# Graph message passing followed by a top-two mixture-of-experts feed-forward layer

A Trainium2 kernel in raw Bass, and a series of changes to it. Each change is traced through the code, then its result is given.

Stage A takes 8 steps of 8 graphs: the tensor engine computes messages, router logits and segment ranks, the scalar engine copies and normalizes, the vector engine computes statistics and routing, and GpSimd takes inverse roots and scatters rows to DRAM by expert pair. Each of these four engines runs a `step(j)` loop from -2 to `STEPS + 1` at its own pace, and counting semaphores are all that orders one engine against another. Stage B walks up to 91 tiles of 128 rows through an 8-slot ring, with both experts' weights split into float16 high and low halves. PSUM is eight fixed banks which the stages reuse. Small tables (`experts`, `tiles_used`, `tile_row`), announced by `tab_ready`, and weights, announced by `weights_ready`, join the two stages.

## The inputs

The reference program's inputs, by name, type and shape:

~~~text
x: float32 [64, 128, 128]
adj: int32 [64, 128, 128]
L0_gnn_W_msg: float32 [128, 128]
L0_gnn_W_upd: float32 [128, 128]
L0_gnn_bias: float32 [128]
L0_ffn_Wr: float32 [128, 8]
L0_ffn_br: float32 [8]
L0_ffn_ln_g: float32 [8, 128]
L0_ffn_ln_b: float32 [8, 128]
L0_ffn_W1: float32 [8, 128, 512]
L0_ffn_b1: float32 [8, 512]
L0_ffn_W2: float32 [8, 512, 128]
L0_ffn_b2: float32 [8, 128]
~~~

## The kernel

This version passes the check below. Parts that the changes do not touch are left out, as marked.

~~~python
import numpy as np
import concourse.bass as bass
from concourse import mybir
from contextlib import ExitStack
F32, F16, BF16, I32 = mybir.dt.float32, mybir.dt.float16, mybir.dt.bfloat16, mybir.dt.int32
ALU = mybir.AluOpType
ACT = mybir.ActivationFunctionType
AX = mybir.AxisListType
P = 128
B, N, D = 64, 128, 128
E, H = 8, 512
C = H // P
TOKENS = B * N
EPS = 1e-5
G = 8
HG = G // 2
STEPS = B // G
PAIRS = [(a, b) for a in range(E) for b in range(a + 1, E)]
NP = len(PAIRS)
SEG = TOKENS + P
PAD_SEG = NP * SEG
TILES = TOKENS // P + NP - 1
RING = 8
MU, RS, WA, WB, TOK, ROW = D, D + 1, D + 2, D + 3, D + 4, D + 8
BIG = -3.0e38
class Done:
    def __init__(self, engine, sem):
        self.engine, self.sem, self.base, self.n = engine, sem, 0, 0
    def __call__(self, instruction):
        instruction.then_inc(self.sem, 1)
        self.n += 1
        return self.base + self.n
    def wait(self, mark):
        self.engine.wait_ge(self.sem, mark)
    def rebase(self, base):
        self.base, self.n = base, 0
def moe_gnn(nc, x, adj, W_msg, W_upd, bias, Wr, br, ln_g, ln_b, W1, b1, W2, b2, out):
    ctx = ExitStack()
    with ctx:
        def sb(name, shape, dt):
            return ctx.enter_context(nc.sbuf_tensor(name, shape, dt))
        def sem(name):
            return ctx.enter_context(nc.semaphore(name))
        rows = nc.dram_tensor("rows", (PAD_SEG + P, ROW), F32, kind="Internal").ap()
# ... lines 45 to 78 left out
        b2t = sb("b2t", [P, E, D], F16)
        b2hi32 = sb("b2hi32", [2, E, D], F32)
        halfsel = sb("halfsel", [2, 1], F32)
        ones2 = sb("ones2", [P, P], F16)
        b1s = sb("b1s", [P, C, E], F32)
        gsc = sb("gsc", [P, E], F32)
        amax = sb("amax", [P, 4], F32)
        amax_all = sb("amax_all", [P, 4], F32)
        amw = sb("amw", [P, E], F32)
        sc = sb("sc", [P, 16], F32)
        X = sb("X", [P, 3, G, D], F32)
        ADJ = sb("ADJ", [P, 2, G, N], I32)
        AF = sb("AF", [P, 2, G, N], F32)
        XN = sb("XN", [P, 2, G, D], F32)
        XNT = sb("XNT", [P, 2, HG * P], F32)
        UH = sb("UH", [P, G, 2 * D + 1], F32)
        T = sb("T", [P, 2, HG, D], F32)
        SR = sb("SR", [P, 4, G, ROW], F32)
        XT = sb("XT", [P, G, D], F32)
        XTT = sb("XTT", [P, 2, HG * P], F32)
# ... lines 99 to 109 left out
        L = sb("L", [P, 4, G, E], F32)
# ... lines 111 to 126 left out
        R = sb("R", [P, RING, ROW], F32)
# ... lines 128 to 135 left out
        bank = [ctx.enter_context(nc.psum_tensor(f"bank{i}", [P, 512], F32)) for i in range(8)]
# ... lines 137 to 171 left out
        N_GNN_W = 8
        N_FFN_W = 3
        def wait_alone(eng, semaphore, value):
            eng.wait_ge(semaphore, value)
            eng.sem_inc(passed, 1)
        def live(j, lag, n):
            return not isinstance(j, int) or 0 <= j - lag < n
        def late(j, k):
            return not isinstance(j, int) or j - k >= 0
        def stage_a(step):
            for j in range(-2, STEPS + 2):
                step(j)
        def group(n):
            return 0 <= n < STEPS
        UH_BANK = (2, 0, 1, 2)
        def messages_of(g):
            return bank[3 + g // 3][:, g % 3 * (D + 1):(g % 3 + 1) * (D + 1)]
        B_FIRST = RING
        B_LAST = B_FIRST + (TILES - 3 - B_FIRST) // RING * RING
        def near(t, th, q, k):
            return t + k, th + (q + k) // RING, (q + k) % RING
        B_BLOCK = RING // 2
        B_SURE = TOKENS // P // RING * RING
        BLOCKS = list(range(B_SURE, B_LAST + 1, B_BLOCK))
        def needed(eng, t):
            used = nc.values_load(tiles_used[0:1, 0:1], engines=[eng.engine], min_val=0, max_val=TILES,
                                  skip_runtime_bounds_check_because="TILES is the most tiles that there can be")
            return eng.If(used > t - 3)
        def stage_b(eng, step, last, rebase=None):
            for t in range(B_FIRST):
                step(t, t // RING, t % RING)
            with eng.Fori(B_FIRST // RING, B_SURE // RING) as i:
                if rebase:
                    rebase(i)
                for q in range(RING):
                    step(RING * i + q, i, q)
            with eng.Fori(B_SURE // RING, B_LAST // RING) as i:
                if rebase:
                    rebase(i)
                for first in range(0, RING, B_BLOCK):
                    with needed(eng, RING * i + first):
                        for q in range(first, first + B_BLOCK):
                            step(RING * i + q, i, q)
            if rebase:
                rebase(B_LAST // RING)
            with needed(eng, B_LAST):
                for t in range(B_LAST, last):
                    step(t, t // RING, t % RING)
        def pad_tails(eng, first, last):
            eng.wait_ge(fill_ready, 1)
            for p in range(first, last, 4):
                ends = nc.values_load_multi_w_load_instructions(
                    fill[0:1, p:p + 4], engines=[eng.engine], min_val=0, max_val=PAD_SEG - P,
                    skip_runtime_bounds_check_because="a segment holds all tokens and a tile more")[1]
                for at in ends:
                    eng.dma_start(rows[bass.ds(at, P), :], padrow[:, :]).then_inc(padded, 16)
        def load_experts(eng, t, n):
            return nc.values_load_multi_w_load_instructions(
                experts[0:1, bass.ds(t, 1), 0:n].rearrange("o t f -> o (t f)"), engines=[eng.engine], min_val=0,
                max_val=E - 1, skip_runtime_bounds_check_because="an expert's index times 0 or 1")[1]
        @block.sync
        def _(sp):
            for n in range(STEPS):
                if n >= 3:
                    sp.wait_ge(x2_ready, 2 * (n - 2))
                sp.dma_start(X[:, n % 3], x[n * G:(n + 1) * G].rearrange("g n f -> n g f"))\
                    .then_inc(x_in[n % 3], 16)
                if n >= 2:
                    sp.wait_ge(adj_f32, n - 1)
                sp.dma_start(ADJ[:, n % 2], adj[n * G:(n + 1) * G].rearrange("g n f -> n g f"))\
                    .then_inc(adj_in[n % 2], 16)
            sp.wait_ge(consts, N_CONSTS)
            sp.dma_start(rows[PAD_SEG:PAD_SEG + P, :], padrow[:, :]).then_inc(padded, 16)
            pad_tails(sp, 0, NP // 2 // 4 * 4)
            for r in range(4):
                sp.wait_ge(scattered[r], 16 * G * len(range(r, STEPS, 4)))
            sp.wait_ge(padded, 16 * (NP + 1))
            sp.wait_ge(tab_ready, 8)
            def load_rows(t, th, q):
                at = nc.values_load(tile_row[0:1, bass.ds(t, 1)], engines=[sp.engine], min_val=0, max_val=PAD_SEG,
                                    skip_runtime_bounds_check_because="a segment's row or that of the padding")
                if late(t, RING):
                    wait_alone(sp, stored[q], 16 * th)
                sp.dma_start(R[:, q], rows[bass.ds(at, P), :]).then_inc(r_in[q], 16)
            def step(t, th, q):
                if live(t, -3, TILES):
                    load_rows(*near(t, th, q, 3))
            for t in range(3):
                load_rows(t, 0, t)
            stage_b(sp, step, TILES)
            def all_stored(tiles):
                for q in range(min(RING, tiles)):
                    sp.wait_ge(stored[q], 16 * len(range(q, tiles, RING)))
            all_stored(B_SURE - 2)
            for t in BLOCKS:
                with needed(sp, t):
                    all_stored(TILES if t == B_LAST else t + B_BLOCK - 2)
        @block.gpsimd
        def _(pool):
            n = [0]
            def const(instruction):
                instruction.then_inc(consts, 1)
                n[0] += 1
            def settle():
                pool.wait_ge(consts, n[0])
            const(pool.memset(ident[:], 0.0))
            const(pool.memset(nhalf[:], -0.5))
# ... lines 279 to 286 left out
            def deviations(n):
                pool.wait_ge(ve1_ready, 2 * (n + 1))
                if n >= 1:
                    pool.wait_ge(xn_ready, G * n)
                pool.tensor_tensor(r1[:], ve1[:], nhalf[:, 0:G], ALU.pow).then_inc(r1_ready, 1)
                pool.wait_ge(r1_ready, 2 * n + 1)
                pool.tensor_tensor(nm1[:, 1], nm1[:, 0], r1[:], ALU.mult).then_inc(r1_ready, 1)
# ... lines 294 to 326 left out
            def scatter(n, graphs):
                if graphs[0] == 0:
                    pool.wait_ge(pos_ready, n + 1)
                for g in graphs:
                    pool.indirect_dma_start(rows[:, :], bass.IndirectOffsetOnAxis(ap=pos[:, n % 2, g:g + 1], axis=0),
                                            SR[:, n % 4, g, :], None).then_inc(scattered[n % 4], 16)
            def step(j):
                if group(j):
                    pool.wait_ge(ve2_ready, 3 * (j + 1))
                    if j >= 1:
                        pool.wait_ge(r2_used, j)
                        pool.wait_ge(xt_ready, G * j)
                    pool.tensor_tensor(r2[:, 0], ve2[:, 0], nhalf[:, 0:G], ALU.pow).then_inc(r2_ready, 1)
                    pool.wait_ge(r2_ready, 3 * j + 1)
                    pool.tensor_tensor(nm2[:, 1], nm2[:, 0], r2[:, 0], ALU.mult).then_inc(r2_ready, 1)
                    pool.tensor_tensor(r2[:, 1], ve2[:, 1], nhalf[:, 0:G], ALU.pow).then_inc(r2_ready, 1)
                if group(j - 2):
                    scatter(j - 2, range(HG))
                if group(j + 2) and j + 2 > 0:
                    deviations(j + 2)
                if group(j - 2):
                    scatter(j - 2, range(HG, G))
                if j == 0:
                    pool.wait_ge(amax_in, 1)
                    pool.partition_all_reduce(amax_all[:], amax[:], P, RMAX).then_inc(amax_out, 1)
            stage_a(step)
            def normal(t, th, q):
                wait_alone(pool, r_in[q], 16 * (th + 1))
                if late(t, 2):
                    wait_alone(pool, xtb_done, t - 1)
                pool.tensor_scalar(xs[:, q % 2], R[:, q, 0:D], R[:, q, MU:MU + 1], R[:, q, RS:RS + 1], ALU.subtract,
                                   ALU.mult).then_inc(xs_ready, 1)
            def store(t, th, q):
                wait_alone(pool, o_ready, t + 1)
                pool.indirect_dma_start(
                    out[:, :], bass.IndirectOffsetOnAxis(ap=R[:, q, TOK:TOK + 1].bitcast(I32), axis=0),
                    o[:, q, :], None, bounds_check=TOKENS - 1, oob_is_err=False).then_inc(stored[q], 16)
            def tile(t, th, q):
                if isinstance(t, int) and t == 0:
                    for s in range(3):
                        normal(s, 0, s)
                if live(t, -3, TILES):
                    normal(*near(t, th, q, 3))
                if live(t, 2, TILES):
                    store(*near(t, th, q, -2))
            stage_b(pool, tile, TILES + 2)
        @block.scalar
        def _(act):
# ... lines 375 to 377 left out
            for g in range(2):
                act.dma_start(bias_rows[:, g, :], bias.rearrange("(o d) -> o d", o=1).partition_broadcast(3))\
                    .then_inc(gnn_w, 16)
            act.dma_start(wr[:], Wr).then_inc(gnn_w, 16)
            act.dma_start(brb[:], br.rearrange("(o e) -> o e", o=1).partition_broadcast(P)).then_inc(gnn_w, 16)
            act.dma_start(b2row[:], b2.rearrange("(o e) d -> o e d", o=1).partition_broadcast(2)).then_inc(gnn_w, 16)
            act.wait_ge(consts, N_EARLY)
            nc.scalar.activation(warm[:], nhalf[:, 0:1], ACT.Exp)
            act.dma_start(small_rows[0:E, :], ln_g).then_inc(ffn_w, 16)
            act.dma_start(small_rows[E:2 * E, :], ln_b).then_inc(ffn_w, 16)
            act.dma_start(small_rows[2 * E:, :], b1.rearrange("e (c p) -> (e c) p", p=P)).then_inc(ffn_w, 16)
            act.dma_start(w1f[:], W1.rearrange("e d h -> d e h")).then_inc(w1_in, 16)
            for e in range(2):
                act.dma_start(w2f[:, e * 4:(e + 1) * 4], W2[e * 4:(e + 1) * 4].rearrange("e (c p) d -> p e c d", p=P))\
                    .then_inc(w2_in, 16)
            def step(j):
                m = j + 1
                if group(m):
                    for h in range(2):
                        act.wait_ge(xnt_done, 2 * m + h + 1)
                        nc.scalar.activation(XNT[:, h], bank[h][:], ACT.Copy).then_inc(xnt_ready, 1)
                for k in range(2 * (j - 1), min(2 * j, E + 2 * C)) if j >= 1 else ():
                    c = k % C
                    if k == 0:
                        act.wait_ge(scales_ready, 1)
                    if k < E:
                        nc.scalar.activation(w1f[:, k], w1f[:, k], ACT.Copy, scale=gsc[:, k:k + 1])\
                            .then_inc(w1_scaled, 1)
                    elif k < E + C:
                        nc.scalar.activation(w2h[c][:], w2f[:, :, c], ACT.Copy, scale=sc[:, 4:5])\
                            .then_inc(high_ready, 1)
                    else:
                        act.wait_ge(w1_scaled, E)
                        nc.scalar.activation(w1h[c][:], w1f[:, :, c * P:(c + 1) * P], ACT.Copy).then_inc(high_ready, 1)
                if group(m):
                    for k in range(4):
                        act.wait_ge(uh_done, 4 * m + k + 1)
                        if m >= 1:
                            act.wait_ge(msg_used, G * m)
                        nc.scalar.activation(UH[:, 2 * k:2 * k + 2, 0:2 * D],
                                             bank[UH_BANK[k]][:].rearrange("p (g d) -> p g d", g=2), ACT.Copy)\
                            .then_inc(uh_ready, 1)
                if group(j + 2):
                    n = j + 2
                    act.wait_ge(adj_in[n % 2], 16 * (n // 2 + 1))
                    if n >= 2:
                        act.wait_ge(msg_done, 3 * (n - 1))
                    nc.scalar.activation(AF[:, n % 2], ADJ[:, n % 2], ACT.Copy).then_inc(adj_f32, 1)
                if group(j):
                    act.wait_ge(r2_ready, 3 * j + 2)
                    if j >= 1:
                        act.wait_ge(xt_done, 2 * j)
                    for g in range(G):
                        nc.scalar.activation(XT[:, g], SR[:, j % 4, g, 0:D], ACT.Identity, bias=nm2[:, 1, g:g + 1],
                                             scale=r2[:, 0, g:g + 1]).then_inc(xt_ready, 1)
                if group(j - 1):
                    act.wait_ge(gap_ready, j)
                    nc.scalar.activation(rt[:, 7], rt[:, 6], ACT.Exp).then_inc(ex_ready, 1)
                if group(j):
                    for h in range(2):
                        act.wait_ge(xt_done, 2 * j + h + 1)
                        nc.scalar.activation(XTT[:, h], bank[h][:], ACT.Copy).then_inc(xtt_ready, 1)
                if group(j + 2):
                    act.wait_ge(r1_ready, 2 * (n + 1))
                    if n >= 2:
                        act.wait_ge(xnt_done, 2 * (n - 1))
                    for g in range(G):
                        nc.scalar.activation(XN[:, n % 2, g], X[:, n % 3, g], ACT.Identity, bias=nm1[:, 1, g:g + 1],
                                             scale=r1[:, g:g + 1]).then_inc(xn_ready, 1)
            stage_a(step)
            nc.scalar.activation(warm[:], nhalf[:, 0:1], ACT.Gelu)
            pad_tails(act, NP // 2 // 4 * 4, NP)
            def tile(t, th, q):
                def high(t, q):
                    act.wait_ge(xtb_done, t + 1)
                    nc.scalar.activation(xh[:, q], bank[6 + q % 2][:, 0:P], ACT.Copy).then_inc(xh_ready, 1)
                def gelu(t, q, k, ex):
                    u = 2 * t + k
                    z = 2 * (q % 2) + k
                    wait_alone(act, z_done, u + 1)
                    for c in range(C):
                        nc.scalar.activation(gl[:, z, c * P:(c + 1) * P], bank[z][:, c * P:(c + 1) * P], ACT.Gelu,
                                             bias=b1c[c][:, bass.ds(ex, 1)], scale=sc[:, 2:3])\
                            .then_inc(g_ready, 1)
                if isinstance(t, int) and t == 0:
                    act.wait_ge(weights_ready, 1 + 2 * C)
                    act.wait_ge(tab_ready, 8)
                    high(0, 0)
                if live(t, -1, TILES):
                    high(t + 1, (q + 1) % RING)
                if live(t, 0, TILES):
                    ex = load_experts(act, t, 2)
                    for c in range(C):
                        for k in range(2):
                            act.lower_ap(b1c[c][:, bass.ds(ex[k], 1)])
                    gelu(t, q, 0, ex[0])
                if live(t, 0, TILES):
                    gelu(t, q, 1, ex[1])
            stage_b(act, tile, TILES)
        @block.tensor
        def _(pe):
            mm = nc.tensor.matmul
            pe.wait_ge(consts, N_EARLY)
            def small_columns():
                ns = 2 * E + E * C
                pe.wait_ge(ffn_w, 16 * N_FFN_W)
                nc.tensor.transpose(bank[7][:, 0:ns], small_rows[:, :], ident[0:ns, 0:ns]).then_inc(setup_pe, 1)
            def beta_products():
                pe.wait_ge(cols_ready, 1)
                pe.wait_ge(w1_in, 16)
                for e in range(E):
                    for c in range(C):
                        mm(bank[7][:, c * E + e:c * E + e + 1], w1f[:, e, c * P:(c + 1) * P],
                           small_cols[:, E + e:E + e + 1], start=True, stop=True).then_inc(setup_pe, 1)
            def messages(m):
                if m >= 1:
                    pe.wait_ge(uh_ready, 4 * m)
                for h in range(2):
                    pe.wait_ge(xn_ready, G * m + HG * (h + 1))
                    for g in range(HG):
                        last = nc.tensor.transpose(bank[h][:, g * P:(g + 1) * P], XN[:, m % 2, h * HG + g, :], ident[:])
                    last.then_inc(xnt_done, 1)
                if m == 0:
                    pe.wait_ge(gnn_w, 16 * N_GNN_W)
                    pe.wait_ge(bias_ready, 1)
                for k in range(4):
                    pe.wait_ge(xnt_ready, 2 * m + k // 2 + 1)
                    if k == 3:
                        pe.wait_ge(uh_ready, 4 * m + 1)
                    to = bank[UH_BANK[k]]
                    for g in range(2):
                        at = (2 * k + g) % HG * P
                        mm(to[:, g * 2 * D:(g + 1) * 2 * D], XNT[:, k // 2, at:at + P], wgnn[:], start=(g == 0),
                           stop=False)
                    mm(to[:].rearrange("p (g d) -> p g d", g=2)[:, :, 0:D], ones_b[0:3, :], bias3[:], start=False,
                       stop=True).then_inc(uh_done, 1)
                pe.wait_ge(adj_f32, m + 1)
                if m >= 1:
                    pe.wait_ge(msg_used, G * m)
                for g in range(G):
                    pe.wait_ge(uh_ready, 4 * m + g // 2 + 1)
                    last = mm(messages_of(g), AF[:, m % 2, g, :], UH[:, g, D:], start=True, stop=True)
                    if g % 3 == 2 or g == G - 1:
                        last.then_inc(msg_done, 1)
            def logits(j):
                for h in range(2):
                    pe.wait_ge(xt_ready, G * j + HG * (h + 1))
                    if h == 0:
                        pe.wait_ge(uh_ready, 4 * min(j + 2, STEPS))
                        if j == STEPS - 1:
                            pe.wait_ge(xtt_ready, 2 * j)
                    for g in range(HG):
                        last = nc.tensor.transpose(bank[h][:, g * P:(g + 1) * P], XT[:, h * HG + g, :], ident[:])
                    last.then_inc(xt_done, 1)
                for h in range(2):
                    pe.wait_ge(xtt_ready, 2 * j + h + 1)
                    if j >= 1:
                        pe.wait_ge(lg_used, j)
                    for g in range(HG):
                        gg = h * HG + g
                        last = mm(bank[6][:, gg * E:(gg + 1) * E], XTT[:, h, g * P:(g + 1) * P], wr[:],
                                  start=True, stop=True)
                    last.then_inc(lg_done, 1)
            def ranks(n):
                pe.wait_ge(oh_ready, n + 1)
                if n >= 1:
                    pe.wait_ge(pos_ready, n)
                mm(bank[7][:, 0:G * NP], tri[:], oh[:].rearrange("p g n -> p (g n)"), start=True, stop=False)
                for k in range(1, G):
                    mm(bank[7][:, k * NP:G * NP], ones_b[:], oh[:, 0:G - k].rearrange("p g n -> p (g n)"),
                       start=False, stop=False)
                mm(bank[7][:, 0:G * NP].rearrange("p (g n) -> p g n", g=G), ones_b[:],
                   carry[:].unsqueeze(1).to_broadcast([P, G, NP]), start=False, stop=True).then_inc(rank_done, 1)
            def totals():
                pe.wait_ge(oh_ready, STEPS)
                pe.wait_ge(lg_used, STEPS)
                for g in range(G):
                    mm(bank[6][:, 0:NP], ones_b[:], oh[:, g], start=(g == 0), stop=False)
                mm(bank[6][:, 0:NP], ones_b[:], carry[:], start=False, stop=True).then_inc(total_done, 1)
            def step(j):
                if j == STEPS + 1:
                    totals()
                if group(j - 2):
                    ranks(j - 2)
                if group(j - 1):
                    logits(j - 1)
                if group(j + 1):
                    messages(j + 1)
                if j == -1:
                    small_columns()
                if j == 0:
                    beta_products()
            stage_a(step)
            pe.wait_ge(fld_ready, 1)
            for f in range(3):
                mm(bank[5][0:1, f * P:(f + 1) * P], fld[:, f:f + 1], ident[:], start=True, stop=True)\
                    .then_inc(fld_row, 1)
            pe.wait_ge(weights_ready, 1 + 2 * C)
            pe.wait_ge(tab_ready, 8)
            def turn(t, q):
                pe.wait_ge(xs_ready, t + 1)
                nc.tensor.transpose(bank[6 + q % 2][:, 0:P], xs[:, q % 2, :], ident[:]).then_inc(xtb_done, 1)
            def up(t, q, k, ex):
                z = 2 * (q % 2) + k
                if k == 0:
                    pe.wait_ge(xl_ready, t + 1)
                for c in range(C):
                    zz = bank[z][:, c * P:(c + 1) * P]
                    wh = w1h[c][:, bass.ds(ex, 1), :]
                    mm(zz, wh, xh[:, q], start=True, stop=False)
                    mm(zz, wh, xl[:, q], start=False, stop=False)
                    last = mm(zz, w1l[c][:, bass.ds(ex, 1), :], xh[:, q], start=False, stop=True)
                last.then_inc(z_done, 1)
# ... lines 591 to 601 left out
            def addresses_up(ex):
                for c in range(C):
                    for w in (w1h, w1l):
                        pe.lower_ap(w[c][:, bass.ds(ex, 1), :], for_matmul_weights=True)
            def addresses_down(ex):
                pe.lower_ap(b2t[:, bass.ds(ex, 1), :])
                for c in range(C):
                    for w in (w2h, w2l):
                        pe.lower_ap(w[c][:, bass.ds(ex, 1), :])
            def tile(t, th, q):
                if isinstance(t, int) and t == 0:
                    turn(0, 0)
                    turn(1, 1)
                ex = load_experts(pe, t, 4)
                if live(t, 0, TILES):
                    addresses_up(ex[0])
                    up(t, q, 0, ex[0])
                if live(t, 2, TILES):
                    addresses_down(ex[2])
                    down(t - 2, (q - 2) % RING, 1, ex[2])
                if live(t, 0, TILES):
                    addresses_up(ex[1])
                    up(t, q, 1, ex[1])
                if live(t, 1, TILES):
                    addresses_down(ex[3])
                    down(t - 1, (q - 1) % RING, 0, ex[3])
                if live(t, -2, TILES):
                    turn(t + 2, (q + 2) % RING)
            stage_b(pe, tile, TILES + 2)
        @block.vector
        def _(v):
            ts, tt, stt = nc.vector.tensor_scalar, nc.vector.tensor_tensor, nc.vector.scalar_tensor_tensor
            done = Done(v, dve)
            def bias_parts():
                v.wait_ge(consts, N_EARLY)
                for k in range(3):
                    done(ts(sel3[:, k:k + 1], tcol[0:3, :], float(k), None, ALU.is_equal))
# ... lines 639 to 650 left out
                done.wait(m)
                stt(bias3[:], bias_part[:, 2], sel3[:, 2:3], bias3[:], ALU.mult, ALU.add).then_inc(bias_ready, 1)
            def columns():
                v.wait_ge(setup_pe, 1)
                nc.vector.tensor_copy(small_cols[:], bank[7][:, 0:2 * E + E * C]).then_inc(cols_ready, 1)
            def scales():
                v.wait_ge(w2_in, 32)
                v.wait_ge(gnn_w, 16 * N_GNN_W)
                done(nc.vector.tensor_reduce(amax[:, 1:2], w2f[:].rearrange("p e c d -> p (e c d)"), AX.X, ALU.max,
                                             apply_absolute_value=True))
                done(nc.vector.tensor_reduce(amax[0:E, 3:4], b2s[:], AX.X, ALU.max, apply_absolute_value=True))
                v.wait_ge(cols_ready, 1)
                done(tt(amw[:], amw[:], small_cols[:, 0:E], ALU.mult))
                v.wait_ge(setup_pe, 1 + E * C)
                mb = done(tt(b1s[:], bank[7][:, 0:E * C].rearrange("p (c e) -> p c e", c=C),
                             small_cols[:, 2 * E:].rearrange("p (e c) -> p c e", c=C), ALU.add))
                done.wait(mb)
                for c in range(C):
                    done(nc.vector.tensor_copy(b1c[c][:], b1s[:, c]))
                done(nc.vector.tensor_reduce(amax[:, 2:3], b1s[:].rearrange("p c e -> p (c e)"), AX.X, ALU.max,
                                             apply_absolute_value=True))
                nc.vector.tensor_reduce(amax[:, 0:1], amw[:], AX.X, ALU.max, apply_absolute_value=True)\
                    .then_inc(amax_in, 1)
                v.wait_ge(amax_out, 1)
                m = done(ts(sc[:, 0:1], amax_all[:, 0:1], 1e-30, None, ALU.max))
                m = done(tt(sc[:, 1:2], amax_all[:, 1:2], amax_all[:, 3:4], ALU.max))
                done.wait(m)
                done(ts(sc[:, 1:2], sc[:, 1:2], 1e-30, None, ALU.max))
                m = done(stt(sc[:, 7:8], sc[:, 0:1], float(D), amax_all[:, 2:3], ALU.mult, ALU.add))
                done.wait(m)
                m = done(ts(sc[:, 8:9], sc[:, 7:8], 1.0, None, ALU.max))
                done.wait(m)
                done(ts(sc[:, 9:10].bitcast(I32), sc[:, 0:1].bitcast(I32), 0x7F800000, None, ALU.bitwise_and))
                done(ts(sc[:, 10:11].bitcast(I32), sc[:, 1:2].bitcast(I32), 0x7F800000, None, ALU.bitwise_and))
                m = done(ts(sc[:, 11:12].bitcast(I32), sc[:, 8:9].bitcast(I32), 0x7F800000, None, ALU.bitwise_and))
                done.wait(m)
                m = done(nc.vector.reciprocal(sc[:, 12:15], sc[:, 9:12]))
                done.wait(m)
                done(ts(sc[:, 2:3], sc[:, 9:10], 2.0 ** -9, None, ALU.mult))
                done(ts(sc[:, 3:4], sc[:, 12:13], 2.0 ** 9, None, ALU.mult))
                done(ts(sc[:, 4:5], sc[:, 13:14], 2.0 ** 9, None, ALU.mult))
                done(ts(sc[:, 5:6], sc[:, 14:15], 2.0 ** 14, None, ALU.mult))
                m = done(tt(sc[:, 6:7], sc[:, 10:11], sc[:, 11:12], ALU.mult))
                done.wait(m)
                done(ts(sc[:, 6:7], sc[:, 6:7], 2.0 ** -23, None, ALU.mult))
                ts(gsc[:], small_cols[:, 0:E], sc[:, 3:4], None, ALU.mult).then_inc(scales_ready, 1)
            def b2_rows():
                done(ts(b2sc[:], b2row[:], sc[0:2, 4:5], None, ALU.mult))
                m = done(ts(ones2[0:2, :], ident[0:2, :], 0.0, sc[0:2, 5:6], ALU.mult, ALU.add))
                done.wait(m)
                m = done(nc.vector.tensor_copy(b2hi[:], b2sc[:]))
                done.wait(m)
                m = done(tt(b2hi32[:], b2sc[:], b2hi[:], ALU.subtract))
                done.wait(m)
                m = done(tt(b2hi32[:], b2hi32[:], b2hi[:], ALU.subtract))
                done.wait(m)
                stt(b2t[0:2].rearrange("p e d -> p (e d)"), b2hi32[:].rearrange("p e d -> p (e d)"), halfsel[:, 0:1],
                    b2hi[:].rearrange("p e d -> p (e d)"), ALU.mult, ALU.add)\
                    .then_inc(weights_ready, 1)
            def low_halves(c):
                v.wait_ge(high_ready, C + c + 1)
                tt(w1l[c][:], w1f[:, :, c * P:(c + 1) * P], w1h[c][:], ALU.subtract).then_inc(weights_ready, 1)
                stt(w2l[c][:], w2f[:, :, c], sc[:, 4:5], w2h[c][:], ALU.mult, ALU.subtract)\
                    .then_inc(weights_ready, 1)
            l, q1, o1_, q2 = (L[:, i] for i in range(4))
            m1, k1, m2, k2, hi, key, gap, ex, den, w1_, w2_, sw, dw, sdw, lo = (rt[:, i] for i in range(15))
            shape = [P, G, E]
            def wide(a):
                return a.unsqueeze(2).to_broadcast(shape)
            class Statistics:
                def __init__(self, rows_of, st, mv):
                    self.rows_of, self.st, self.mv, self.marks = rows_of, st, mv, []
                def one(self):
                    k = len(self.marks)
                    if k < G:
                        self.marks.append(done(nc.vector.bn_stats(self.st[:, k], self.rows_of(k))))
                    elif k < 2 * G:
                        done.wait(self.marks[k - G])
                        self.marks.append(done(nc.vector.bn_aggr(self.mv[:, k - G], self.st[:, k - G])))
                def rest(self):
                    while len(self.marks) < 2 * G:
                        self.one()
                    return self.marks[-1]
            def residual(j):
# ... lines 735 to 744 left out
                done.wait(m)
                stt(dg[:, 2], dg[:, 3], 0.0, dg[:, 1], ALU.is_gt, ALU.mult).then_inc(deg_ready, 1)
                v.wait_ge(deg_ready, j + 1)
                for g in range(G):
# ... lines 749 to 752 left out
                for h in range(2):
                    v.wait_ge(msg_used, HG * (2 * j + h + 1))
                    stt(SR[:, j % 4, h * HG:(h + 1) * HG, 0:D], T[:, h], 0.0, X[:, j % 3, h * HG:(h + 1) * HG],
                        ALU.max, ALU.add).then_inc(x2_ready, 1)
                v.wait_ge(x2_ready, 2 * (j + 1))
            def places(n, stats):
# ... lines 759 to 792 left out
                with nc.allow_low_precision(reason="sums of whole numbers below 2**24"):
                    nc.vector.tensor_reduce(pos[:, n % 2], rk[:], AX.X, ALU.add).then_inc(pos_ready, 1)
            def route(n, stats):
                v.wait_ge(lg_done, 2 * (n + 1))
# ... lines 797 to 839 left out
            def tails():
                v.wait_ge(total_done, 1)
                m = done(nc.vector.tensor_copy(cntf[:], bank[6][:, 0:NP]))
                done(ts(cnti[:], bank[6][:, 0:NP], float(P - 1), None, ALU.add))
                done.wait(m)
                tt(fill[:], cntf[0:1], rowb[0:1, 0], ALU.add).then_inc(fill_ready, 1)
            class Nothing:
                def one(self):
                    pass
            def step(j):
                stats1 = Nothing()
                if group(j):
                    residual(j)
                    stats2 = Statistics(lambda g: SR[:, j % 4, g, 0:D], st2, mv2)
                if group(j):
                    m = stats2.rest()
                    if j >= 1:
                        v.wait_ge(r2_ready, 3 * j)
                    done.wait(m)
                    ts(ve2[:, 0], mv2[:, :, 1], EPS, None, ALU.add).then_inc(ve2_ready, 1)
                    ts(nm2[:, 0], mv2[:, :, 0], -1.0, None, ALU.mult).then_inc(ve2_ready, 1)
                    v.wait_ge(ve2_ready, 3 * j + 1)
                    stt(ve2[:, 1], ve2[:, 0], EPS, mv2[:, :, 1], ALU.mult, ALU.add).then_inc(ve2_ready, 1)
                if group(j + 2):
                    n = j + 2
                    v.wait_ge(x_in[n % 3], 16 * (n // 3 + 1))
                    stats1 = Statistics(lambda g: X[:, n % 3, g], st1, mv1)
                if j == STEPS + 1:
                    tails()
                if group(j - 2):
                    places(j - 2, stats1)
                if group(j - 1):
                    route(j - 1, stats1)
                if group(j + 2):
                    m = stats1.rest()
                    if n >= 1:
                        v.wait_ge(r1_ready, 2 * n)
                    done.wait(m)
                    ts(ve1[:], mv1[:, :, 1], EPS, None, ALU.add).then_inc(ve1_ready, 1)
                    ts(nm1[:, 0], mv1[:, :, 0], -1.0, None, ALU.mult).then_inc(ve1_ready, 1)
                if group(j):
                    done(nc.vector.tensor_copy(SR[:, j % 4, :, MU], mv2[:, :, 0]))
                    v.wait_ge(r2_ready, 3 * (j + 1))
                    nc.vector.tensor_copy(SR[:, j % 4, :, RS], r2[:, 1]).then_inc(r2_used, 1)
                if j == -2:
                    bias_parts()
                if j == -1:
                    v.wait_ge(consts, N_CONSTS)
                    v.wait_ge(w1_in, 16)
                    done(nc.vector.tensor_reduce(amw[:], w1f[:], AX.X, ALU.max, apply_absolute_value=True))
                    columns()
                if j == 0:
                    scales()
                if STEPS - 1 <= j <= STEPS:
                    low_halves(j - STEPS + 1)
# ... lines 895 to 924 left out
            done.wait(m)
            done(nc.vector.tensor_reduce(fld[:, 0:1], tw[:, 0], AX.X, ALU.add))
            done(nc.vector.tensor_reduce(fld[:, 1:2], tw[:, 2], AX.X, ALU.add))
            m = done(nc.vector.tensor_reduce(fld[:, 2:3], tw[:, 3], AX.X, ALU.add))
            done.wait(m)
            ts(fld[:, 2:3], fld[:, 2:3], float(PAD_SEG), None, ALU.add).then_inc(fld_ready, 1)
            b2_rows()
            low_halves(2)
            low_halves(3)
            v.wait_ge(fld_row, 3)
            for k in range(2):
                nc.vector.tensor_copy(experts[:, :, k], bank[5][0:1, k * P:(k + 1) * P]).then_inc(tab_ready, 1)
                back = 1 if k == 0 else 2
                nc.vector.tensor_copy(experts[:, back:, 3 - k], bank[5][0:1, k * P:(k + 1) * P - back])\
                    .then_inc(tab_ready, 1)
            nc.vector.memset(experts[:, 0, 3:4], 0).then_inc(tab_ready, 1)
            nc.vector.memset(experts[:, 0:2, 2:3], 0).then_inc(tab_ready, 1)
            nc.vector.tensor_copy(tiles_used[:], last[0:1, NP - 1:NP]).then_inc(tab_ready, 1)
            nc.vector.tensor_copy(tile_row[:], bank[5][0:1, 2 * P:3 * P]).then_inc(tab_ready, 1)
            def low(t, q):
                v.wait_ge(xh_ready, t + 1)
                tt(xl[:, q], bank[6 + q % 2][:, 0:P], xh[:, q], ALU.subtract).then_inc(xl_ready, 1)
            def high_half(t, q, k):
                u, z = 2 * t + k, 2 * (q % 2) + k
                v.wait_ge(g_ready, C * (u + 1))
                ts(hh[:, z], gl[:, z], sc[:, 5:6], None, ALU.mult).then_inc(h_ready, 1)
            def low_half(t, q, k):
                u, z = 2 * t + k, 2 * (q % 2) + k
                v.wait_ge(h_ready, 2 * u + 1)
                stt(hl[:, z], gl[:, z], sc[:, 5:6], hh[:, z], ALU.mult, ALU.subtract).then_inc(h_ready, 1)
            def combine_a(t, th, q):
                v.wait_ge(y_done, 2 * (t + 1))
                done(stt(o1[:, q % 2], bank[4 + q % 2][:, 0:D], R[:, q, WA:WA + 1], R[:, q, 0:D], ALU.mult,
                         ALU.add))
            def combine_b(t, th, q, a_done):
                done.wait(a_done)
                stt(o[:, q], bank[4 + q % 2][:, D:2 * D], R[:, q, WB:WB + 1], o1[:, q % 2], ALU.mult, ALU.add)\
                    .then_inc(o_ready, 1)
            def tile(t, th, q):
                _, th2, q2 = near(t, th, q, -2)
                if isinstance(t, int) and t == 0:
                    low(0, 0)
                if live(t, 2, TILES):
                    combine_a(t - 2, th2, q2)
                    a_done = done.base + done.n
                if live(t, -1, TILES):
                    low(t + 1, (q + 1) % RING)
                if live(t, 0, TILES):
                    high_half(t, q, 0)
                if live(t, 2, TILES):
                    combine_b(t - 2, th2, q2, a_done)
                if live(t, 0, TILES):
                    low_half(t, q, 0)
                    high_half(t, q, 1)
                    low_half(t, q, 1)
            v.wait_ge(tab_ready, 8)
            before_b = done.base + done.n
            def rebase_b(i):
                done.rebase(before_b + RING * i - 2)
            stage_b(v, tile, TILES + 2, rebase_b)
N_CONSTS = 11 + 3 + 3 * (E - 1) + 5
N_EARLY = 6
RMAX = bass.bass_isa.ReduceOp.max
_INS = ["x", "adj", "L0_gnn_W_msg", "L0_gnn_W_upd", "L0_gnn_bias", "L0_ffn_Wr", "L0_ffn_br", "L0_ffn_ln_g",
        "L0_ffn_ln_b", "L0_ffn_W1", "L0_ffn_b1", "L0_ffn_W2", "L0_ffn_b2"]
def kernel(**inputs):
# ... lines 991 to 995 left out
    for name in _INS:
        a = _np.ascontiguousarray(inputs[name])
        arrays[f"in_{name}"] = a
        args.append(nc.dram_tensor(f"in_{name}", a.shape, mybir.dt.from_np(a.dtype), kind="ExternalInput").ap())
    out = nc.dram_tensor("out_rows", (TOKENS, D), F32, kind="ExternalOutput").ap()
# ... lines 1001 to 1004 left out
~~~

## The check

Each version is built for the chip and then run in the instruction-level simulator with its race detector on. The run must end, and the outputs must be finite and agree with the reference within bounds. A version can fail by a data race (a PSUM bank conflict among them), a semaphore race, a deadlock, NaN or inf, wrong values, a read of memory that it has not written, or a refusal by the build. The simulator fills memory that was never written with NaN and refuses most reads of bytes that still belong to an earlier tile.

## Change 1, to the kernel above

~~~diff
--- before.py
+++ after.py
@@ -461,7 +461,7 @@
                             .then_inc(g_ready, 1)
                 if isinstance(t, int) and t == 0:
                     act.wait_ge(weights_ready, 1 + 2 * C)
-                    act.wait_ge(tab_ready, 8)
+                    act.wait_ge(tab_ready, 7)
                     high(0, 0)
                 if live(t, -1, TILES):
                     high(t + 1, (q + 1) % RING)
@@ -484,7 +484,6 @@
                 nc.tensor.transpose(bank[7][:, 0:ns], small_rows[:, :], ident[0:ns, 0:ns]).then_inc(setup_pe, 1)
             def beta_products():
                 pe.wait_ge(cols_ready, 1)
-                pe.wait_ge(w1_in, 16)
                 for e in range(E):
                     for c in range(C):
                         mm(bank[7][:, c * E + e:c * E + e + 1], w1f[:, e, c * P:(c + 1) * P],
@@ -555,12 +554,14 @@
                     mm(bank[6][:, 0:NP], ones_b[:], oh[:, g], start=(g == 0), stop=False)
                 mm(bank[6][:, 0:NP], ones_b[:], carry[:], start=False, stop=True).then_inc(total_done, 1)
             def step(j):
-                if j == STEPS + 1:
-                    totals()
-                if group(j - 2):
+                if j == STEPS:
                     ranks(j - 2)
                 if group(j - 1):
                     logits(j - 1)
+                if j == STEPS + 1:
+                    totals()
+                if group(j - 2) and j != STEPS:
+                    ranks(j - 2)
                 if group(j + 1):
                     messages(j + 1)
                 if j == -1:
~~~

The change lowers the scalar engine's `tab_ready` wait from 8 to 7, drops the `w1_in` wait from `beta_products`, and reorders `ranks`, `logits` and `totals` in the tensor engine's `step`. Two things are to be checked: whether every wait in the reordered `step` can be met by work that does not wait on later tensor instructions, and whether `cols_ready` implies that `w1f` has landed.

For `j` from 2 to 7, `logits(j - 1)` now precedes `ranks(j - 2)`. At 8 `ranks(6)` still comes before `logits(7)`, and at 9 `totals()` still comes before `ranks(7)`. `logits(j - 1)` awaits `xt_ready`, `uh_ready` and `xtt_ready`, all given in scalar step `j - 1`, and `lg_used` at `j - 1`, which covers groups through `j - 2`. That scalar step's `gap_ready` wait is also at `j - 1`. Both belong to `route(j - 2)` in vector step `j - 1`, while `places(j - 2)` stands in vector step `j`. The newest ranks needed by then are `ranks(j - 3)`, issued in tensor step `j - 1`, so no circle forms.

In vector step -1, `v.wait_ge(w1_in, 16)` stands before `columns()`, whose copy increments `cols_ready`. One DMA feeds `w1_in`, and 16 is its full count, so `cols_ready` implies that `w1f` has landed.

The first seven `tab_ready` increments cover `experts` and `tiles_used`, the only two of the three tables that the scalar engine reads. The strict FIFO vector queue puts `tile_row` eighth, and only the sync engine loads it.

Verdict: it passes the check.

Result: the version passed the check.

## Change 2, to the kernel above

~~~diff
--- before.py
+++ after.py
@@ -82,8 +82,8 @@
         ones2 = sb("ones2", [P, P], F16)
         b1s = sb("b1s", [P, C, E], F32)
         gsc = sb("gsc", [P, E], F32)
-        amax = sb("amax", [P, 4], F32)
-        amax_all = sb("amax_all", [P, 4], F32)
+        amax = sb("amax", [P, 6], F32)
+        amax_all = sb("amax_all", [P, 6], F32)
         amw = sb("amw", [P, E], F32)
         sc = sb("sc", [P, 16], F32)
         X = sb("X", [P, 3, G, D], F32)
@@ -460,7 +460,7 @@
                                              bias=b1c[c][:, bass.ds(ex, 1)], scale=sc[:, 2:3])\
                             .then_inc(g_ready, 1)
                 if isinstance(t, int) and t == 0:
-                    act.wait_ge(weights_ready, 1 + 2 * C)
+                    act.wait_ge(weights_ready, 1 + 3 * C)
                     act.wait_ge(tab_ready, 8)
                     high(0, 0)
                 if live(t, -1, TILES):
@@ -482,13 +482,11 @@
                 ns = 2 * E + E * C
                 pe.wait_ge(ffn_w, 16 * N_FFN_W)
                 nc.tensor.transpose(bank[7][:, 0:ns], small_rows[:, :], ident[0:ns, 0:ns]).then_inc(setup_pe, 1)
-            def beta_products():
-                pe.wait_ge(cols_ready, 1)
-                pe.wait_ge(w1_in, 16)
-                for e in range(E):
-                    for c in range(C):
-                        mm(bank[7][:, c * E + e:c * E + e + 1], w1f[:, e, c * P:(c + 1) * P],
-                           small_cols[:, E + e:E + e + 1], start=True, stop=True).then_inc(setup_pe, 1)
+            def beta_products(e):
+                for c in range(C):
+                    at = G * E + c * E + e
+                    mm(bank[6][:, at:at + 1], w1f[:, e, c * P:(c + 1) * P], small_cols[:, E + e:E + e + 1],
+                       start=True, stop=True).then_inc(setup_pe, 1)
             def messages(m):
                 if m >= 1:
                     pe.wait_ge(uh_ready, 4 * m)
@@ -565,14 +563,12 @@
                     messages(j + 1)
                 if j == -1:
                     small_columns()
-                if j == 0:
-                    beta_products()
             stage_a(step)
             pe.wait_ge(fld_ready, 1)
             for f in range(3):
                 mm(bank[5][0:1, f * P:(f + 1) * P], fld[:, f:f + 1], ident[:], start=True, stop=True)\
                     .then_inc(fld_row, 1)
-            pe.wait_ge(weights_ready, 1 + 2 * C)
+            pe.wait_ge(weights_ready, 1 + 3 * C)
             pe.wait_ge(tab_ready, 8)
             def turn(t, q):
                 pe.wait_ge(xs_ready, t + 1)
@@ -660,15 +656,13 @@
                                              apply_absolute_value=True))
                 done(nc.vector.tensor_reduce(amax[0:E, 3:4], b2s[:], AX.X, ALU.max, apply_absolute_value=True))
                 v.wait_ge(cols_ready, 1)
-                done(tt(amw[:], amw[:], small_cols[:, 0:E], ALU.mult))
-                v.wait_ge(setup_pe, 1 + E * C)
-                mb = done(tt(b1s[:], bank[7][:, 0:E * C].rearrange("p (c e) -> p c e", c=C),
-                             small_cols[:, 2 * E:].rearrange("p (e c) -> p c e", c=C), ALU.add))
-                done.wait(mb)
-                for c in range(C):
-                    done(nc.vector.tensor_copy(b1c[c][:], b1s[:, c]))
-                done(nc.vector.tensor_reduce(amax[:, 2:3], b1s[:].rearrange("p c e -> p (c e)"), AX.X, ALU.max,
+                done(nc.vector.tensor_reduce(amax[:, 5:6], amw[:], AX.X, ALU.max))
+                m = done(tt(amw[:], amw[:], small_cols[:, 0:E], ALU.mult))
+                done(nc.vector.tensor_reduce(amax[:, 4:5], small_cols[:, E:2 * E], AX.X, ALU.max,
                                              apply_absolute_value=True))
+                done(nc.vector.tensor_reduce(amax[:, 2:3], small_cols[:, 2 * E:], AX.X, ALU.max,
+                                             apply_absolute_value=True))
+                done.wait(m)
                 nc.vector.tensor_reduce(amax[:, 0:1], amw[:], AX.X, ALU.max, apply_absolute_value=True)\
                     .then_inc(amax_in, 1)
                 v.wait_ge(amax_out, 1)
@@ -677,6 +671,9 @@
                 done.wait(m)
                 done(ts(sc[:, 1:2], sc[:, 1:2], 1e-30, None, ALU.max))
                 m = done(stt(sc[:, 7:8], sc[:, 0:1], float(D), amax_all[:, 2:3], ALU.mult, ALU.add))
+                m = done(stt(sc[:, 8:9], amax_all[:, 4:5], float(D), amax_all[:, 5:6], ALU.mult, ALU.mult))
+                done.wait(m)
+                m = done(tt(sc[:, 7:8], sc[:, 7:8], sc[:, 8:9], ALU.add))
                 done.wait(m)
                 m = done(ts(sc[:, 8:9], sc[:, 7:8], 1.0, None, ALU.max))
                 done.wait(m)
@@ -694,6 +691,13 @@
                 done.wait(m)
                 done(ts(sc[:, 6:7], sc[:, 6:7], 2.0 ** -23, None, ALU.mult))
                 ts(gsc[:], small_cols[:, 0:E], sc[:, 3:4], None, ALU.mult).then_inc(scales_ready, 1)
+            def b1_columns():
+                v.wait_ge(setup_pe, 1 + E * C)
+                m = done(tt(b1s[:], bank[6][:, G * E:G * E + E * C].rearrange("p (c e) -> p c e", c=C),
+                            small_cols[:, 2 * E:].rearrange("p (e c) -> p c e", c=C), ALU.add))
+                done.wait(m)
+                for c in range(C):
+                    nc.vector.tensor_copy(b1c[c][:], b1s[:, c]).then_inc(weights_ready, 1)
             def b2_rows():
                 done(ts(b2sc[:], b2row[:], sc[0:2, 4:5], None, ALU.mult))
                 m = done(ts(ones2[0:2, :], ident[0:2, :], 0.0, sc[0:2, 5:6], ALU.mult, ALU.add))
@@ -928,6 +932,7 @@
             m = done(nc.vector.tensor_reduce(fld[:, 2:3], tw[:, 3], AX.X, ALU.add))
             done.wait(m)
             ts(fld[:, 2:3], fld[:, 2:3], float(PAD_SEG), None, ALU.add).then_inc(fld_ready, 1)
+            b1_columns()
             b2_rows()
             low_halves(2)
             low_halves(3)
~~~

The change moves the beta products to `bank[6]`, gives `beta_products` an expert argument, removes its call from `step`, bounds the bias from maxima, and adds `b1_columns`. Two things are to be checked: whether columns `G * E` onward of `bank[6]` hold the products when `b1_columns` reads them, and whether `setup_pe` reaches the `1 + E * C` that `b1_columns` waits for.

Before stage B, only `beta_products(e)` would write columns `G * E` = 64 to 95 of `bank[6]`, and no line calls it. `logits` writes columns 0 to 63 and `totals` columns 0 to 27. The products therefore never exist, but `b1_columns` waits before it reads them, so the count decides first.

`setup_pe` gets one increment from `small_columns()`. The other 32 sit in the uncalled function, while `v.wait_ge(setup_pe, 1 + E * C)` asks for 1 + 8 * 4 = 33. The semaphore stays at 1, and the vector engine stops there after `fld_ready`.

Everything behind that line is then missing. `low_halves(0)` and `low_halves(1)` have brought `weights_ready` to 4; the four `b1c` copies, `b2_rows` and two more `low_halves` would bring it to 13. The scalar and tensor engines both wait for `1 + 3 * C` = 13. `tab_ready` stays at 0, so the sync engine waits for 8 and loads no row, and GpSimd waits for `r_in[0]` at 16. No engine can move: the kernel deadlocks.

Verdict: it deadlocks.

Result: the version deadlocked.

~~~text
DeadlockException: Deadlock detected!
simulate(): machine quiescent with 17 timeline(s) still parked — deadlock:
  core 0 I-1036: parked on SemWait { wait: SyncWait { sync_type: semaphore, id: 155, ant_name: Some("r_in0"), wait_mode: sem_ge_imm, wait_value: Some(16), wait_reg: None }, receive_overhead_ns: 8 }
  core 0 I-176: parked on SemWait { wait: SyncWait { sync_type: semaphore, id: 151, ant_name: Some("tab_ready"), wait_mode: sem_ge_imm, wait_value: Some(8), wait_reg: None }, receive_overhead_ns: 0 }
  core 0 I-1919: parked on SemWait { wait: SyncWait { sync_type: semaphore, id: 154, ant_name: Some("weights_ready"), wait_mode: sem_ge_imm, wait_value: Some(13), wait_reg: None }, receive_overhead_ns: 4 }
[cut]
~~~

## Change 3, on top of change 1

~~~diff
--- before.py
+++ after.py
@@ -246,26 +246,17 @@
             for r in range(4):
                 sp.wait_ge(scattered[r], 16 * G * len(range(r, STEPS, 4)))
             sp.wait_ge(padded, 16 * (NP + 1))
-            sp.wait_ge(tab_ready, 8)
+            sp.wait_ge(tab_ready, 7)
             def load_rows(t, th, q):
-                at = nc.values_load(tile_row[0:1, bass.ds(t, 1)], engines=[sp.engine], min_val=0, max_val=PAD_SEG,
-                                    skip_runtime_bounds_check_because="a segment's row or that of the padding")
-                if late(t, RING):
-                    wait_alone(sp, stored[q], 16 * th)
-                sp.dma_start(R[:, q], rows[bass.ds(at, P), :]).then_inc(r_in[q], 16)
-            def step(t, th, q):
-                if live(t, -3, TILES):
-                    load_rows(*near(t, th, q, 3))
-            for t in range(3):
-                load_rows(t, 0, t)
-            stage_b(sp, step, TILES)
-            def all_stored(tiles):
-                for q in range(min(RING, tiles)):
-                    sp.wait_ge(stored[q], 16 * len(range(q, tiles, RING)))
-            all_stored(B_SURE - 2)
-            for t in BLOCKS:
-                with needed(sp, t):
-                    all_stored(TILES if t == B_LAST else t + B_BLOCK - 2)
+                if live(t, 0, TILES):
+                    at = nc.values_load(tile_row[0:1, bass.ds(t, 1)], engines=[sp.engine], min_val=0, max_val=PAD_SEG,
+                                        skip_runtime_bounds_check_because="a segment's row or that of the padding")
+                    if late(t, RING):
+                        wait_alone(sp, stored[q], 16 * th)
+                    sp.dma_start(R[:, q], rows[bass.ds(at, P), :]).then_inc(r_in[q], 16)
+            stage_b(sp, load_rows, TILES)
+            for q in range(RING):
+                sp.wait_ge(stored[q], 16 * len(range(q, TILES, RING)))
         @block.gpsimd
         def _(pool):
             n = [0]
@@ -336,10 +327,10 @@
                     if j >= 1:
                         pool.wait_ge(r2_used, j)
                         pool.wait_ge(xt_ready, G * j)
-                    pool.tensor_tensor(r2[:, 0], ve2[:, 0], nhalf[:, 0:G], ALU.pow).then_inc(r2_ready, 1)
-                    pool.wait_ge(r2_ready, 3 * j + 1)
+                    pool.tensor_tensor(r2[:].rearrange("p a g -> p (a g)"), ve2[:].rearrange("p a g -> p (a g)"),
+                                       nhalf[:], ALU.pow).then_inc(r2_ready, 1)
+                    pool.wait_ge(r2_ready, 2 * j + 1)
                     pool.tensor_tensor(nm2[:, 1], nm2[:, 0], r2[:, 0], ALU.mult).then_inc(r2_ready, 1)
-                    pool.tensor_tensor(r2[:, 1], ve2[:, 1], nhalf[:, 0:G], ALU.pow).then_inc(r2_ready, 1)
                 if group(j - 2):
                     scatter(j - 2, range(HG))
                 if group(j + 2) and j + 2 > 0:
@@ -381,35 +372,19 @@
             act.dma_start(wr[:], Wr).then_inc(gnn_w, 16)
             act.dma_start(brb[:], br.rearrange("(o e) -> o e", o=1).partition_broadcast(P)).then_inc(gnn_w, 16)
             act.dma_start(b2row[:], b2.rearrange("(o e) d -> o e d", o=1).partition_broadcast(2)).then_inc(gnn_w, 16)
-            act.wait_ge(consts, N_EARLY)
-            nc.scalar.activation(warm[:], nhalf[:, 0:1], ACT.Exp)
             act.dma_start(small_rows[0:E, :], ln_g).then_inc(ffn_w, 16)
             act.dma_start(small_rows[E:2 * E, :], ln_b).then_inc(ffn_w, 16)
             act.dma_start(small_rows[2 * E:, :], b1.rearrange("e (c p) -> (e c) p", p=P)).then_inc(ffn_w, 16)
-            act.dma_start(w1f[:], W1.rearrange("e d h -> d e h")).then_inc(w1_in, 16)
+            act.dma_start(w1f[:], W1.rearrange("e d h -> d e h")).then_inc(ffn_w, 16)
             for e in range(2):
                 act.dma_start(w2f[:, e * 4:(e + 1) * 4], W2[e * 4:(e + 1) * 4].rearrange("e (c p) d -> p e c d", p=P))\
-                    .then_inc(w2_in, 16)
+                    .then_inc(ffn_w, 16)
             def step(j):
                 m = j + 1
                 if group(m):
                     for h in range(2):
                         act.wait_ge(xnt_done, 2 * m + h + 1)
                         nc.scalar.activation(XNT[:, h], bank[h][:], ACT.Copy).then_inc(xnt_ready, 1)
-                for k in range(2 * (j - 1), min(2 * j, E + 2 * C)) if j >= 1 else ():
-                    c = k % C
-                    if k == 0:
-                        act.wait_ge(scales_ready, 1)
-                    if k < E:
-                        nc.scalar.activation(w1f[:, k], w1f[:, k], ACT.Copy, scale=gsc[:, k:k + 1])\
-                            .then_inc(w1_scaled, 1)
-                    elif k < E + C:
-                        nc.scalar.activation(w2h[c][:], w2f[:, :, c], ACT.Copy, scale=sc[:, 4:5])\
-                            .then_inc(high_ready, 1)
-                    else:
-                        act.wait_ge(w1_scaled, E)
-                        nc.scalar.activation(w1h[c][:], w1f[:, :, c * P:(c + 1) * P], ACT.Copy).then_inc(high_ready, 1)
-                if group(m):
                     for k in range(4):
                         act.wait_ge(uh_done, 4 * m + k + 1)
                         if m >= 1:
@@ -424,7 +399,7 @@
                         act.wait_ge(msg_done, 3 * (n - 1))
                     nc.scalar.activation(AF[:, n % 2], ADJ[:, n % 2], ACT.Copy).then_inc(adj_f32, 1)
                 if group(j):
-                    act.wait_ge(r2_ready, 3 * j + 2)
+                    act.wait_ge(r2_ready, 2 * (j + 1))
                     if j >= 1:
                         act.wait_ge(xt_done, 2 * j)
                     for g in range(G):
@@ -444,8 +419,20 @@
                     for g in range(G):
                         nc.scalar.activation(XN[:, n % 2, g], X[:, n % 3, g], ACT.Identity, bias=nm1[:, 1, g:g + 1],
                                              scale=r1[:, g:g + 1]).then_inc(xn_ready, 1)
+                for k in range(3 * (j - 1), min(3 * j, E + 2 * C)) if j >= 1 else ():
+                    c = k % C
+                    if k == 0:
+                        act.wait_ge(scales_ready, 1)
+                    if k < E:
+                        nc.scalar.activation(w1f[:, k], w1f[:, k], ACT.Copy, scale=gsc[:, k:k + 1])\
+                            .then_inc(w1_scaled, 1)
+                    elif k < E + C:
+                        nc.scalar.activation(w2h[c][:], w2f[:, :, c], ACT.Copy, scale=sc[:, 4:5])\
+                            .then_inc(high_ready, 1)
+                    else:
+                        act.wait_ge(w1_scaled, E)
+                        nc.scalar.activation(w1h[c][:], w1f[:, :, c * P:(c + 1) * P], ACT.Copy).then_inc(high_ready, 1)
             stage_a(step)
-            nc.scalar.activation(warm[:], nhalf[:, 0:1], ACT.Gelu)
             pad_tails(act, NP // 2 // 4 * 4, NP)
             def tile(t, th, q):
                 def high(t, q):
~~~

The change simplifies the row loads, merges two power operations on `r2`, moves the weight loads onto `ffn_w`, reschedules the weight scaling, and drops the warm-up activations. Two things are to be checked: whether `tab_ready` at 7 covers the write of `tile_row` that `load_rows` reads, and whether `r2_ready`, `w1_in` and `w2_in` reach every count that the vector engine awaits.

The vector engine increments `tab_ready` for four `experts` copies, two memsets, `tiles_used` as seventh and `tile_row` as eighth. The sync engine waits for 7 and then loads `tile_row`, so its read is not covered. That is a fault, but one met only after stage A.

GpSimd now gives `r2_ready` 2 per step, while the vector engine awaits `3 * (j + 1)`. `w1_in` and `w2_in` get no increment at all, so vector step -1 stops at `v.wait_ge(w1_in, 16)`. Such a stop shows only when nothing else can move.

The tensor engine gets to a third place before that. The scalar engine issues six DMAs on `ffn_w` before its steps, 96 in all, while `small_columns()` waits for `16 * N_FFN_W` = 48. In tensor step -1 only `messages(0)` precedes that wait, and its bias comes from vector step -2. The Trainium skill's DMA page says that a DMA's 16 increments come from engines finishing independently, so `w1f` or `w2f` increments can fill the 48 while `small_rows` is incomplete. The wait is a semaphore race, harmful on a chip too.

Verdict: it fails with a semaphore race.

Result: the version failed with a semaphore race.

~~~text
SemaphoreRace: PE (I-3169) waits for semaphore $102 ffn_w >= 48, which can be met by Activation (I-1295) (incremented it to 16), Activation (I-1296) (incremented it to 32), Activation (I-1297) (incremented it to 48) and also by Activation (I-1298) (incremented it to 64), Activation (I-1299) (incremented it to 80), Activation (I-1300) (incremented it to 96): on hardware the wait may pass after either.
~~~

## Change 4, to the kernel above

~~~diff
--- before.py
+++ after.py
@@ -82,8 +82,8 @@
         ones2 = sb("ones2", [P, P], F16)
         b1s = sb("b1s", [P, C, E], F32)
         gsc = sb("gsc", [P, E], F32)
-        amax = sb("amax", [P, 4], F32)
-        amax_all = sb("amax_all", [P, 4], F32)
+        amax = sb("amax", [P, 6], F32)
+        amax_all = sb("amax_all", [P, 6], F32)
         amw = sb("amw", [P, E], F32)
         sc = sb("sc", [P, 16], F32)
         X = sb("X", [P, 3, G, D], F32)
@@ -460,7 +460,7 @@
                                              bias=b1c[c][:, bass.ds(ex, 1)], scale=sc[:, 2:3])\
                             .then_inc(g_ready, 1)
                 if isinstance(t, int) and t == 0:
-                    act.wait_ge(weights_ready, 1 + 2 * C)
+                    act.wait_ge(weights_ready, 1 + 3 * C)
                     act.wait_ge(tab_ready, 8)
                     high(0, 0)
                 if live(t, -1, TILES):
@@ -482,13 +482,11 @@
                 ns = 2 * E + E * C
                 pe.wait_ge(ffn_w, 16 * N_FFN_W)
                 nc.tensor.transpose(bank[7][:, 0:ns], small_rows[:, :], ident[0:ns, 0:ns]).then_inc(setup_pe, 1)
-            def beta_products():
-                pe.wait_ge(cols_ready, 1)
-                pe.wait_ge(w1_in, 16)
-                for e in range(E):
-                    for c in range(C):
-                        mm(bank[7][:, c * E + e:c * E + e + 1], w1f[:, e, c * P:(c + 1) * P],
-                           small_cols[:, E + e:E + e + 1], start=True, stop=True).then_inc(setup_pe, 1)
+            def beta_products(e):
+                for c in range(C):
+                    at = G * E + c * E + e
+                    mm(bank[6][:, at:at + 1], w1f[:, e, c * P:(c + 1) * P], small_cols[:, E + e:E + e + 1],
+                       start=True, stop=True).then_inc(setup_pe, 1)
             def messages(m):
                 if m >= 1:
                     pe.wait_ge(uh_ready, 4 * m)
@@ -566,13 +564,16 @@
                 if j == -1:
                     small_columns()
                 if j == 0:
-                    beta_products()
+                    pe.wait_ge(cols_ready, 1)
+                    pe.wait_ge(w1_in, 16)
+                    for e in range(E):
+                        beta_products(e)
             stage_a(step)
             pe.wait_ge(fld_ready, 1)
             for f in range(3):
                 mm(bank[5][0:1, f * P:(f + 1) * P], fld[:, f:f + 1], ident[:], start=True, stop=True)\
                     .then_inc(fld_row, 1)
-            pe.wait_ge(weights_ready, 1 + 2 * C)
+            pe.wait_ge(weights_ready, 1 + 3 * C)
             pe.wait_ge(tab_ready, 8)
             def turn(t, q):
                 pe.wait_ge(xs_ready, t + 1)
@@ -660,15 +661,13 @@
                                              apply_absolute_value=True))
                 done(nc.vector.tensor_reduce(amax[0:E, 3:4], b2s[:], AX.X, ALU.max, apply_absolute_value=True))
                 v.wait_ge(cols_ready, 1)
-                done(tt(amw[:], amw[:], small_cols[:, 0:E], ALU.mult))
-                v.wait_ge(setup_pe, 1 + E * C)
-                mb = done(tt(b1s[:], bank[7][:, 0:E * C].rearrange("p (c e) -> p c e", c=C),
-                             small_cols[:, 2 * E:].rearrange("p (e c) -> p c e", c=C), ALU.add))
-                done.wait(mb)
-                for c in range(C):
-                    done(nc.vector.tensor_copy(b1c[c][:], b1s[:, c]))
-                done(nc.vector.tensor_reduce(amax[:, 2:3], b1s[:].rearrange("p c e -> p (c e)"), AX.X, ALU.max,
+                done(nc.vector.tensor_reduce(amax[:, 5:6], amw[:], AX.X, ALU.max))
+                m = done(tt(amw[:], amw[:], small_cols[:, 0:E], ALU.mult))
+                done(nc.vector.tensor_reduce(amax[:, 4:5], small_cols[:, E:2 * E], AX.X, ALU.max,
                                              apply_absolute_value=True))
+                done(nc.vector.tensor_reduce(amax[:, 2:3], small_cols[:, 2 * E:], AX.X, ALU.max,
+                                             apply_absolute_value=True))
+                done.wait(m)
                 nc.vector.tensor_reduce(amax[:, 0:1], amw[:], AX.X, ALU.max, apply_absolute_value=True)\
                     .then_inc(amax_in, 1)
                 v.wait_ge(amax_out, 1)
@@ -677,6 +676,9 @@
                 done.wait(m)
                 done(ts(sc[:, 1:2], sc[:, 1:2], 1e-30, None, ALU.max))
                 m = done(stt(sc[:, 7:8], sc[:, 0:1], float(D), amax_all[:, 2:3], ALU.mult, ALU.add))
+                m = done(stt(sc[:, 8:9], amax_all[:, 4:5], float(D), amax_all[:, 5:6], ALU.mult, ALU.mult))
+                done.wait(m)
+                m = done(tt(sc[:, 7:8], sc[:, 7:8], sc[:, 8:9], ALU.add))
                 done.wait(m)
                 m = done(ts(sc[:, 8:9], sc[:, 7:8], 1.0, None, ALU.max))
                 done.wait(m)
@@ -694,6 +696,13 @@
                 done.wait(m)
                 done(ts(sc[:, 6:7], sc[:, 6:7], 2.0 ** -23, None, ALU.mult))
                 ts(gsc[:], small_cols[:, 0:E], sc[:, 3:4], None, ALU.mult).then_inc(scales_ready, 1)
+            def b1_columns():
+                v.wait_ge(setup_pe, 1 + E * C)
+                m = done(tt(b1s[:], bank[6][:, G * E:G * E + E * C].rearrange("p (c e) -> p c e", c=C),
+                            small_cols[:, 2 * E:].rearrange("p (e c) -> p c e", c=C), ALU.add))
+                done.wait(m)
+                for c in range(C):
+                    nc.vector.tensor_copy(b1c[c][:], b1s[:, c]).then_inc(weights_ready, 1)
             def b2_rows():
                 done(ts(b2sc[:], b2row[:], sc[0:2, 4:5], None, ALU.mult))
                 m = done(ts(ones2[0:2, :], ident[0:2, :], 0.0, sc[0:2, 5:6], ALU.mult, ALU.add))
@@ -928,6 +937,7 @@
             m = done(nc.vector.tensor_reduce(fld[:, 2:3], tw[:, 3], AX.X, ALU.add))
             done.wait(m)
             ts(fld[:, 2:3], fld[:, 2:3], float(PAD_SEG), None, ALU.add).then_inc(fld_ready, 1)
+            b1_columns()
             b2_rows()
             low_halves(2)
             low_halves(3)
~~~

The change writes the beta products to `bank[6]`, bounds the bias from maxima so that `scales` no longer waits for them, and forms `b1c` later in `b1_columns`. Two things are to be checked: whether the products in `bank[6]` stay intact until `b1_columns` reads them, and whether every `beta_products` read of `w1f` is ordered before the scalar engine scales `w1f` in place.

The products take columns 64 to 95 of `bank[6]` in tensor step 0, before any `logits`. Later, `logits` writes columns 0 to 63 and `totals` 0 to 27, each opening with `start=True`. By the Trainium skill's PSUM page that clears written bits over the bank, not data, and each product is one complete matmul, so nothing depends on those bits. The next writer of columns 64 to 95 is `turn(0, 0)`, behind `weights_ready` at `1 + 3 * C` = 13. That needs every increment: 4 from the `b1c` copies, 1 from `b2_rows`, 8 from `low_halves`. The copies follow the add that reads the bank, so the products stay intact.

`scales_ready` no longer follows the products. The scaling of `w1f` starts in scalar step 1, where `m` is 2 and `act.wait_ge(xnt_done, 2 * m + h + 1)` asks for 5 and 6 first. Those counts come from transposes of `messages(2)` in tensor step 1, after all 32 products of step 0. The skill's TensorE page has matmuls complete in program order, so every read of `w1f` is over.

Verdict: it passes the check.

Result: the version passed the check.
